# A change to a kernel

A Trainium2 kernel in raw Bass. Each change is traced through the code before it is run; then its result is given, and at the end why.

## The inputs

The reference program's inputs, by name, type and shape:

~~~text
x: float32 [4, 512, 512]
ctx_1024: float32 [4, 512, 256]
L0_attn_w_qkv: float32 [512, 1536]
L0_attn_w_o: float32 [512, 512]
L0_xattn_in_proj_w: float32 [512, 256]
L0_xattn_conv_w: float32 [512, 4]
L0_xattn_conv_b: float32 [512]
L0_xattn_x_proj_w: float32 [48, 512]
L0_xattn_dt_proj_w: float32 [512, 16]
L0_xattn_dt_proj_b: float32 [512]
L0_xattn_A_log: float32 [512, 16]
L0_xattn_D: float32 [512]
L0_ffn_w_fc: float32 [2048, 512]
L0_ffn_w_proj: float32 [512, 2048]
~~~

## The kernel

This version passes the check below. Parts that the changes do not touch are left out, as marked.

~~~python
from contextlib import ExitStack
import concourse.bass as bass
from concourse import mybir
F32 = mybir.dt.float32
F32R = mybir.dt.float32r
BF16 = mybir.dt.bfloat16
ALU = mybir.AluOpType
ACT = mybir.ActivationFunctionType
AX = mybir.AxisListType
P = 128
B, L, DM = 4, 512, 512
NH, HD = 16, 32
HALF = HD // 2
DC, DS, DR, TAPS = 256, 16, 16, 4
FF = 4 * DM
LT = L // P
ET = DM // P
KD = DM // P
KC = DC // P
FT = FF // P
SCALE = float(HD) ** -0.5
EPS = 1e-5
EPS_Q = 1e-6
Q_B = 128.0
MASKED = -1e30
SLOTS = B * 8
SUBS = 4
CH = 256
XF = 7
P_AT = [0, 512, 1024, 896]
P_W = 1280
TICKS = 12
POOL_CH = (1, 3)
def schedule():
    out = []
    def at(slot, tick, *items):
        out.extend((TICKS * slot + tick, item) for item in items)
    def mixer(s):
        if s < SLOTS:
            for k in range(SUBS):
                j = SUBS * s + k
                at(s, 3 * k - 3, ("exp", j), ("dbu", j))
                at(s, 3 * k, ("scan", j))
                at(s, 3 * k + 1, ("ch", j))
                at(s, 3 * k + 3.2, ("y", j))
            at(s, 13, ("yacc", s))
            if s:
                at(s, -12, ("stack", s))
            for n in range(5):
                at(s, n, ("s", s, n))
                at(s, 6.5 + n, ("t", s, n))
            at(s, 5.5, ("mt", s))
            at(s, 12.5, ("pv", s))
            if s % 2:
                n = s // 2
                at(s, 13.2, ("zt", n))
                at(s, 15.5, ("zb", n))
                at(s, 16.6, ("norm", n))
    def before(b):
        s = 8 * (b - 1)
        if b == 0:
            for t in range(LT):
                at(-8, 2 * t, ("xload", b, t), ("ln1a", b, t))
                at(-8, 2 * t + 2, ("ln1b", b, t))
            at(-8, 0, ("cload", b))
            for et in range(ET):
                at(-7, 3 * et, ("inproj", b, et))
                at(-6, et, ("silu", b, et))
            at(-6, 6, ("xproj", b))
            at(-6, 8, *[("bcload", b, 0, k) for k in range(SUBS)])
            times = {"rot": [(-5, 0), (-4, 0), (0, 2), (0, 7)], "dt": [(-4, -4), (-4, 9), (1, 3), (2, 0)],
                     "v": [(-2, 0), (-2, 3), (1, 6), (2, 3)]}
            at(-3, 3, ("stack", 0))
            gap = 3
        else:
            if b == 1:
                loads = [(0, 4), (0, 4.1), (2, 4.2), (2, 5.2)]
                sums = [(1, 8), (1, 9), (2, 4.5), (2, 5.5)]
                turns = [(2, 4), (2, 5), (2, 6), (2, 7)]
            else:
                loads = [(-1, 4), (-1, 4.1), (0, 10.6), (1, 1.6)]
                sums = [(0, 8 + 3 * t) for t in range(LT)]
                turns = [(0, 10 + 3 * t) for t in range(LT)]
            for t in range(LT):
                at(s + loads[t][0], loads[t][1], ("xload", b, t))
                at(s + sums[t][0], sums[t][1], ("ln1a", b, t))
                at(s + turns[t][0], turns[t][1], ("ln1b", b, t))
            at(s, 0, ("cload", b))
            for et in range(ET):
                slot, tick = ((1, 10), (2, 5), (3, 5), (4, 5))[et]
                at(s + slot, tick, ("inproj", b, et))
                at(s + 4, 9 + 0.5 * et, ("silu", b, et))
            at(s + 5, 0, ("xproj", b))
            for k in range(SUBS):
                at(s + 7, 3 * k + 3, ("bcload", b, 0, k))
            times = {"rot": [(2, 8), (3, 8), (4, 8), (6, 2)], "dt": [(5, 9), (6, 10), (7, 5), (8, 11)],
                     "v": [(7, 0), (7, 8), (8, 1), (8, 4)]}
            gap = 6
        for n, (slot, tick) in enumerate(times["rot"]):
            slot += s if b else 0
            second = tick + (gap if b == 0 else (6, 6, 8, 3)[n])
            at(slot, tick, ("rot", b, n, 0))
            at(slot, second, ("rot", b, n, 1))
            at(slot, second + 1.5, ("hi", b, n))
            at(slot, second + 2.2, ("lo", b, n))
        for et, (slot, tick) in enumerate(times["dt"]):
            slot += s if b else 0
            at(slot, tick, ("dt", b, et))
            at(slot, tick + 1.8, ("delta", b, et))
        for n, (slot, tick) in enumerate(times["v"]):
            at(slot + (s if b else 0), tick, ("v", b, n // 2, n % 2))
        for k in range(SUBS):
            at(8 * b + 3, 3 * k + 3, ("bcload", b, 1, k))
    def after(b):
        s = 8 * (b + 1)
        at(s, 0, ("resid", b))
        for n, (slot, tick) in enumerate(((0, 8), (1, 2), (1, 8), (2, 2))):
            at(s + slot, tick, ("wo", b, n // 2, n % 2))
        at(s + 2, 4, ("ln2a", b))
        at(s + 2, 6, ("ln2b", b))
        for et in range(ET):
            at(s + 4, 9.1 + 0.5 * et, ("gate", b, et))
            at(s + 5 + et // 2, (5.5, 10)[et % 2], ("yt", b, et))
        at(s + 7, 0, ("x2store", b))
    def weights():
        for w, start in ((0, TICKS * (SLOTS - 7)), (1, TICKS * SLOTS)):
            at(0, start, ("fwload", w))
            step = (5, 1.5)[w]
            for c in range(4):
                at(0, start + (12, 7)[w] + step * c, ("wsum", w, c))
            begin = start + (12, 7)[w] + 4 * step
            at(0, begin, ("wtot", w))
            for c in range(4):
                at(0, begin + 2 + (6, 2.5)[w] * c, ("tern", w, c))
    def feed_forward(t):
        s = SLOTS + 1 + t
        at(max(s - 3, SLOTS), 0, ("fxload", t))
        if t == 0:
            at(SLOTS, 1.2, ("xa", t), ("xb", t), ("xc", t))
        else:
            at(s - 2, 3.6, ("xa", t))
            at(s - 2, 5.6, ("xb", t))
            at(s - 2, 7.6, ("xc", t))
        at(s - 1, 8.5, ("xt", t))
        for n in range(4):
            at(s, 2 * n, ("fc", t, n))
            at(s + 1, 2 * n + 1, ("ht", t, n))
        at(s, 8.6, ("hstat", t))
        at(s, 9.4, ("hnmr", t))
        for h in range(2):
            at(s, 9.6 + 0.7 * h, ("hn", t, h))
            at(s, 12 + 0.4 * h, ("hq", t, h))
        at(s, 11.7, ("hscale", t))
        at(s + 1, 9, ("proj", t))
    for s in range(SLOTS):
        mixer(s)
    for b in range(B):
        before(b)
        after(b)
    weights()
    for t in range(B * LT):
        feed_forward(t)
    return out
LAG = {
    "pe": {"ln1b": 0.6, "zt": 0.6},
    "act": {"ln1b": 1.2, "inproj": 0.6, "xproj": 0.6, "dt": 0.6, "v": 0.8, "mt": 0.3, "t": 0.5, "zb": 0.6,
            "xt": 0.6, "fc": 1.2, "ht": 0.9},
    "dve": {"s": 0.5, "inproj": 1.2, "rot": 0.8, "wo": 0.9, "gate": 0.5, "yt": 0.6, "zt": 1.2,
            "wtot": 0.6, "xt": 1.2, "fc": 2.0, "ht": 1.5, "hn": 0.8, "proj": 3.2},
    "pool": {"ln1a": 0.1, "ln2a": 0.4, "xa": 0.1, "xb": 0.1, "hstat": 0.1},
    "sp": {"xproj": 1.0, "lo": 0.5, "proj": 4.0},
}
def order(engine):
    lag = LAG[engine]
    return [item for _, item in sorted(((t + lag.get(i[0], 0), i) for t, i in schedule()), key=lambda x: x[0])]
ORDER = {engine: order(engine) for engine in LAG}
def chunk_uses():
    holds, number, last = [], {}, {}
    for item in ORDER["pe"]:
        kind, *a = item
        if kind not in ("rot", "v", "wo"):
            continue
        key = (kind, a[0], a[1])
        if key not in number:
            number[key] = len(holds)
            holds.append(a[1] + {"rot": 0, "v": 4, "wo": 6}[kind])
        last[number[key]] = item
    return holds, number, last
CHUNK, CHUNK_OF, LAST_USER = chunk_uses()
LOAD_AFTER = {item: c + 2 for c, item in LAST_USER.items() if c + 2 < len(CHUNK)}
EMPTIED_BY = {"ln1b": "act", "inproj": "act", "xproj": "act", "dt": "act", "v": "act", "zb": "act",
              "rot": "dve", "wo": "dve", "yt": "dve", "zt": "dve", "wtot": "dve"}
TASK = {item: n for n, item in enumerate(x for x in ORDER["pe"] if x[0] in EMPTIED_BY)}
FREED = {}
for _who in ("act", "dve"):
    for _n, _item in enumerate(x for x in ORDER[_who] if EMPTIED_BY.get(x[0]) == _who):
        FREED[TASK[_item]] = (_who, _n + 1)
TURNS = [x for x in ORDER["pe"] if x[0] in ("xt", "ht")]
assert all([x for x in ORDER[e] if x[0] in ("xt", "ht")] == TURNS for e in ("act", "dve"))
TURN = {item: n for n, item in enumerate(TURNS)}
SCRATCH = {x[:3]: n for n, x in enumerate(x for x in ORDER["dve"] if x[0] in ("lo", "delta"))}
SCRATCH.update({("rot" if k[0] == "lo" else "dt", *k[1:]): n for k, n in list(SCRATCH.items())})
def scratch_after(item):
    return SCRATCH[item] + 1
def layer_kernel(nc, t_in, out):
    sems = {}
    with ExitStack() as ctx:
        base = [(nc.sbuf_base + 31) // 32 * 32]
        def sb(name, shape, dt=F32):
            size = 4 if dt in (F32, F32R) else 2
            n = size
            for d in shape[1:]:
                n *= d
            at = base[0]
            base[0] += (n + 31) // 32 * 32
            assert base[0] <= nc.sbuf_usable_end, (name, base[0], nc.sbuf_usable_end)
            return nc.alloc_sbuf_tensor_at(name, shape, dt, offset=at)
        def sem(name):
            sems[name] = ctx.enter_context(nc.semaphore(name))
            return sems[name]
        ident = sb("ident", [P, P])
        ones = sb("ones", [P, P])
        neg_half = sb("neg_half", [P, 4])
# ... lines 224 to 284 left out
        c_bc = sb("c_bc", [P, 8, L])
        q_st = sb("q_st", [P, 2, 2, L], F32R)
        k_st = sb("k_st", [P, 2, 2, L], F32R)
        u = sb("u", [P, ET, L])
        delta = sb("delta", [P, ET, L])
        du = sb("du", [P, ET, L])
        da = sb("da", [P, 2, 2, L])
        hb = sb("hb", [P, 3, 2, L])
        v_sb = sb("v_sb", [P, LT, DM])
        p_t = sb("p_t", [P, 2, P_W])
        base[0] = late
        raw.append(sb("raw_pr", [P, 4, FF]))
        base[0] = late
        t_pr = sb("t_pr", [P, FT, DM], F32R)
        xf = sb("xf", [P, XF, DM])
        xq = sb("xq", [P, 2, DM])
        xq_hi = sb("xq_hi", [P, 2, KD, P], F32R)
        xq_lo = sb("xq_lo", [P, 2, KD, P], F32R)
        h_sb = sb("h_sb", [P, 2, FF])
        hq_hi = sb("hq_hi", [P, FT, P], F32R)
        hq_lo = sb("hq_lo", [P, FT, P], F32R)
        y_out = sb("y_out", [P, 2, DM])
        ps = ctx.enter_context(nc.psum_tensor("ps", [P, 8, 512], F32))
        M = [ps[:, 0, :], ps[:, 1, :]]
        R = [ps[:, 2 + n, :] for n in range(3)]
        O_B, Z_B = ps[:, 5, :], ps[:, 6, :]
        Y_B = ps[:, 7, :]
        UP = [ps[:, 2, :], ps[:, 3, :]]
        TR = [ps[:, 4, :], ps[:, 7, :]]
        DOWN = [ps[:, 5, :], ps[:, 6, :]]
        qk_d = nc.dram_tensor("qk_d", [B, 2, NH, 4, HALF, L], F32, kind="Internal").ap()
        bc_d = nc.dram_tensor("bc_d", [B, 2 * DS, L], F32, kind="Internal").ap()
        x2_d = nc.dram_tensor("x2_d", [B, LT, P, DM], F32, kind="Internal").ap()
        consts_in = sem("consts_in")
        w_in = [sem(f"w_in{i}") for i in range(2)]
        x_in_s = [sem(f"x_in{i}") for i in range(2)]
        ctx_in_s = sem("ctx_in_s")
        stack_in = [sem(f"stack_in{i}") for i in range(2)]
        bc_in = [sem(f"bc_in{i}") for i in range(SUBS)]
        resid_in = sem("resid_in")
        hl_stored = sem("hl_stored")
        bc_stored = sem("bc_stored")
        x2_stored = sem("x2_stored")
        pool_set = sem("pool_set")
        a_exp = sem("a_exp")
        a_ready = sem("a_ready")
        pick_ready = sem("pick_ready")
        m_full = sem("m_full")
        m_free = {"act": sem("m_free_act"), "dve": sem("m_free_dve")}
        ln1_var = sem("ln1_var")
        ln1_rstd = sem("ln1_rstd")
        ln1_done = sem("ln1_done")
        conv_done = sem("conv_done")
        u_ready = sem("u_ready")
        sp_ready = sem("sp_ready")
        delta_ready = sem("delta_ready")
        du_ready = sem("du_ready")
        scratch_free = sem("scratch_free")
        rot_done = sem("rot_done")
        hi_ready = sem("hi_ready")
        da_ready = sem("da_ready")
        dbu_ready = sem("dbu_ready")
        scan_done = sem("scan_done")
        ch_done = {"dve": sem("ch_done_dve"), "pool": sem("ch_done_pool")}
        y_done = sem("y_done")
        yacc_done = sem("yacc_done")
        s_full = sem("s_full")
        max_done = sem("max_done")
        m_row_ready = sem("m_row_ready")
        t_full = sem("t_full")
        p_ready = sem("p_ready")
        pv_done = sem("pv_done")
        z_copied = sem("z_copied")
        norm_done = sem("norm_done")
        ln2_var = sem("ln2_var")
        ln2_rstd = sem("ln2_rstd")
        ln2_ready = sem("ln2_ready")
        gate_ready = sem("gate_ready")
        gated = sem("gated")
        act_own = sem("act_own")
        dve_own = sem("dve_own")
        fw_in = [sem("fw_in0"), sem("fw_in1")]
        wsum_ready = sem("wsum_ready")
        tern_done = sem("tern_done")
        xf_in = [sem(f"xf_in{i}") for i in range(XF)]
        fx_var = sem("fx_var")
        fx_pow = sem("fx_pow")
        xq_done = sem("xq_done")
        tr_full = sem("tr_full")
        tr_hi = sem("tr_hi")
        tr_free = sem("tr_free")
        fc_full = sem("fc_full")
        gelu_done = sem("gelu_done")
        fh_var = sem("fh_var")
        fh_pow = sem("fh_pow")
        fh_nmr = sem("fh_nmr")
        hn_done = sem("hn_done")
        hq_done = sem("hq_done")
        proj_full = sem("proj_full")
        y_ready = sem("y_ready")
        y_stored = [sem("y_stored0"), sem("y_stored1")]
        CONSTS = [
            (ident, t_in["ident"]), (pick_f, t_in["pick"]), (in_w, t_in["in_w"]), (small, t_in["small"]),
            (xp_w, t_in["xp_w"]), (dt_w, t_in["dt_w"]), (cos, t_in["cos"]), (sin, t_in["sin"]),
        ]
        ALL_CONSTS = 16 * len(CONSTS)
        def sub(j):
            return j // 32, j // 16 % 2, j // 4 % 4, j % 4
        def freed(eng, n):
            if n >= 2:
                who, count = FREED[n - 2]
                eng.wait_ge(m_free[who], count)
        def emptied(eng, n):
            who, count = FREED[n]
            eng.wait_ge(m_free[who], count)
        def wait_ch(eng, j):
            mine = "pool" if j % SUBS in POOL_CH else "dve"
            eng.wait_ge(ch_done[mine], sum((i % SUBS in POOL_CH) == (mine == "pool") for i in range(j + 1)))
        def ring_free(r):
            if r >= 3:
                p, n = divmod(r - 3, 11)
                if n < 5:
                    nc.tensor.wait_ge(max_done, 5 * p + n + 1)
                elif n == 5:
                    nc.tensor.wait_ge(m_row_ready, p + 1)
                else:
                    nc.tensor.wait_ge(p_ready, 5 * p + n - 5)
        def slots_over(eng):
            eng.wait_ge(t_full, 5 * SLOTS)
            eng.wait_ge(pv_done, SLOTS)
            eng.wait_ge(y_done, SUBS * SLOTS)
            eng.wait_ge(yacc_done, SLOTS)
        class Own:
            def __init__(self, eng, s):
                self.eng, self.s, self.n = eng, s, 0
            def done(self, ins):
                ins.then_inc(self.s, 1)
                self.n += 1
            def settle(self):
                self.eng.wait_ge(self.s, self.n)
        S_UNITS = [[(0, 3, 0)], [(0, 2, 0), (0, 0, 384)], [(1, 3, 0)], [(1, 2, 0), (1, 0, 384)],
                   [(0, 1, 0), (1, 1, 256)]]
        T_UNITS = [[(0, 0, 0)], [(0, 1, 0), (0, 3, 384)], [(1, 0, 0)], [(1, 1, 0), (1, 3, 384)],
# ... lines 428 to 430 left out
        def _(sp):
            for dst, src in CONSTS:
                sp.dma_start(dst[:], src).then_inc(consts_in, 16)
            def load_chunk(c):
                sp.dma_start(w_ring[:, c % 2], t_in["w_attn"][CHUNK[c]]).then_inc(w_in[c % 2], 16)
            load_chunk(0)
            load_chunk(1)
            for item in ORDER["sp"]:
# ... lines 439 to 496 left out
                elif kind == "fwload":
# ... lines 498 to 503 left out
                    else:
                        sp.wait_ge(dbu_ready, SUBS * SLOTS)
                        for k in range(2):
                            wait_ch(sp, SUBS * SLOTS - 1 - k)
                    for c in range(4):
                        sp.dma_start(raw[w][:, c, :], t_in[("w_fc", "w_pr")[w]][:, FF * c:FF * c + FF]).then_inc(fw_in[w], 16)
                elif kind == "fxload":
# ... lines 511 to 514 left out
                    else:
                        sp.wait_ge(t_full, 5 * SLOTS)
                    sp.dma_start(xf[:, t % XF, :], x2_d[t // LT, t % LT]).then_inc(xf_in[t % XF], 16)
                elif kind == "proj":
# ... lines 519 to 524 left out
        def _(pool):
# ... lines 526 to 535 left out
            for kind, *a in ORDER["pool"]:
                if kind == "dbu":
# ... lines 538 to 541 left out
                    if j >= 3:
                        pool.wait_ge(y_done, j - 2)
                    nc.gpsimd.tensor_tensor(hb[:, j % 3], du[:, et, :].unsqueeze(1).to_broadcast([P, 2, L]),
                                            b_bc[:, 2 * k:2 * k + 2, :], ALU.mult).then_inc(dbu_ready, 1)
                elif kind == "ch" and a[0] % SUBS in POOL_CH:
                    j, = a
                    k = j % SUBS
                    pool.wait_ge(scan_done, j + 1)
                    nc.gpsimd.tensor_tensor(hb[:, j % 3], hb[:, j % 3], c_bc[:, 2 * k:2 * k + 2, :], ALU.mult)\
                        .then_inc(ch_done["pool"], 1)
                elif kind == "ln1a":
# ... lines 553 to 557 left out
                elif kind == "ln2a":
                    b, = a
                    pool.wait_ge(ln2_var, b + 1)
                    nc.gpsimd.tensor_tensor(rstd2[:], ve2[:], neg_half[:], ALU.pow).then_inc(ln2_rstd, 1)
                elif kind in ("xa", "xb"):
                    t, = a
                    n = (kind == "xb")
                    pool.wait_ge(fx_var, 2 * t + n + 1)
                    nc.gpsimd.tensor_tensor(fx[:, t % 4, 2 + n:3 + n], fx[:, t % 4, 4 + n:5 + n],
# ... lines 567 to 573 left out
        def _(act):
# ... lines 575 to 579 left out
            for kind, *a in ORDER["act"]:
# ... lines 581 to 592 left out
                elif kind == "ln1b":
                    b, t = a
                    n = TASK[kind, b, t]
                    act.wait_ge(m_full, n + 1)
                    if b and t == 0:
                        act.wait_ge(m_full, TASK["v", b - 1, 1, 1] + 1)
                    nc.scalar.activation(xn_t[:, :, P * t:P * t + P], M[n % 2].rearrange("p (d k) -> p d k", d=KD),
# ... lines 600 to 680 left out
                elif kind == "zb":
                    g, = a
                    n = TASK[kind, g]
                    act.wait_ge(m_full, n + 1)
                    if g % 4 == 0 and g:
                        act.wait_ge(m_full, TASK["wo", g // 4 - 1, 1, 1] + 1)
                    nc.scalar.activation(o_t[:, g % 4, :], M[n % 2], ACT.Copy).then_inc(m_free["act"], 1)
# ... lines 688 to 717 left out
                elif kind == "hn":
# ... lines 719 to 721 left out
                    nc.scalar.activation(half, half, ACT.Identity, bias=fh[:, t % 4, 3:4],
                                         scale=fh[:, t % 4, 2:3]).then_inc(hn_done, 1)
        @block.tensor
        def _(pe):
            pe.wait_ge(consts_in, ALL_CONSTS)
            pe.wait_ge(pool_set, 10)
            def chunk_in(c):
                pe.wait_ge(w_in[c % 2], 16 * (c // 2 + 1))
            for kind, *a in ORDER["pe"]:
                if kind == "ln1b":
# ... lines 732 to 735 left out
                    for d in range(KD):
                        mm = nc.tensor.transpose(M[n % 2][:, P * d:P * d + P], x_in[:, i % 2, P * d:P * d + P],
                                                 ident[:])
                    mm.then_inc(m_full, 1)
                elif kind == "inproj":
# ... lines 741 to 744 left out
                    for d in range(KC):
                        mm = nc.tensor.matmul(M[n % 2], in_w[:, d, P * et:P * et + P], ctx_in[:, d, :],
                                              start=(d == 0), stop=(d == KC - 1))
                    mm.then_inc(m_full, 1)
                elif kind == "xproj":
# ... lines 750 to 753 left out
                    for et in range(ET):
                        mm = nc.tensor.matmul(M[n % 2][0:DR + 2 * DS, :], xp_w[:, et, :], u[:, et, :],
                                              start=(et == 0), stop=(et == ET - 1))
                    mm.then_inc(m_full, 1)
                elif kind == "dt":
# ... lines 759 to 761 left out
                    freed(pe, n)
                    nc.tensor.matmul(M[n % 2], dt_w[:, P * et:P * et + P], x_dbl[0:DR, :], start=True, stop=True)\
                        .then_inc(m_full, 1)
                elif kind == "rot":
# ... lines 766 to 771 left out
                    for d in range(KD):
                        mm = nc.tensor.matmul(M[task % 2], w_ring[:, c % 2, d, P * half:P * half + P],
                                              xn_t[:, d, :], start=(d == 0), stop=(d == KD - 1))
                    mm.then_inc(m_full, 1)
                elif kind == "v":
                    b, c, tt = a
                    wc = CHUNK_OF[kind, b, c]
                    n = TASK[kind, b, c, tt]
                    chunk_in(wc)
                    emptied(pe, TASK["ln1b", b, LT - 1])
                    freed(pe, n)
                    for m in range(2):
                        t = 2 * tt + m
                        for d in range(KD):
                            mm = nc.tensor.matmul(M[n % 2][:, CH * m:CH * m + CH], xn_t[:, d, P * t:P * t + P],
                                                  w_ring[:, wc % 2, d, :], start=(d == 0), stop=(d == KD - 1))
                    mm.then_inc(m_full, 1)
                elif kind == "s":
                    p, n = a
                    pe.wait_ge(stack_in[p % 2], 160 * (p // 2 + 1))
                    ring_free(11 * p + n)
                    bank = R[(11 * p + n) % 3]
                    for h, i, col in S_UNITS[n]:
                        w = P * (i + 1)
                        nc.tensor.matmul(bank[:, col:col + w], q_st[:, p % 2, h, P * i:P * i + P],
                                         k_st[:, p % 2, h, 0:w], start=True, stop=False)
                        mm = nc.tensor.matmul(bank[:, col + w - P:col + w], ident_b[:], mask_qk[:],
                                              start=False, stop=True)
                    mm.then_inc(s_full, 1)
                elif kind == "mt":
                    p, = a
                    pe.wait_ge(max_done, 5 * p + 5)
                    ring_free(11 * p + 5)
                    for i in range(LT):
                        mm = nc.tensor.transpose(R[(11 * p + 5) % 3][0:2, P * i:P * i + P], m_col[:, i, :], ident[:])
                    mm.then_inc(s_full, 1)
                elif kind == "t":
                    p, n = a
                    pe.wait_ge(m_row_ready, p + 1)
                    pe.wait_ge(pick_ready, 1)
                    ring_free(11 * p + 6 + n)
                    bank = R[(11 * p + 6 + n) % 3]
                    for h, jt, col in T_UNITS[n]:
                        w = L - P * jt
                        nc.tensor.matmul(bank[:, col:col + w], k_st[:, p % 2, h, P * jt:P * jt + P],
                                         q_st[:, p % 2, h, P * jt:L], start=True, stop=False)
                        nc.tensor.matmul(bank[:, col:col + P], ident_b[:], mask_kq[:], start=False, stop=False)
                        mm = nc.tensor.matmul(bank[:, col:col + w], pick[:, h, :], m_row[:, P * jt:L],
                                              start=False, stop=True)
                    mm.then_inc(t_full, 1)
                elif kind == "pv":
                    p, = a
                    b, sb_ = divmod(p, 8)
                    pe.wait_ge(p_ready, 5 * (p + 1))
                    emptied(pe, TASK["v", b, sb_ // 4, 1])
                    if p % 2 == 0 and p:
                        pe.wait_ge(norm_done, p // 2)
                    for jt in range(LT):
                        for h in range(2):
                            head = 2 * sb_ + h
                            rhs = p_t[:, h, P_AT[jt]:P_AT[jt] + L - P * jt]
                            for lhs, bank, quad in ((v_sb[:, jt, HD * head:HD * head + HD], O_B, 2 * (p % 2) + h),
                                                    (ones[:, 0:HD], Z_B, (2 * (p % 2) + h + 2) % 4)):
                                mm = nc.tensor.matmul(bank[HD * quad:HD * quad + HD, P * jt:L], lhs, rhs,
                                                      start=(jt == 0), stop=(jt == LT - 1))
                    mm.then_inc(pv_done, 1)
                elif kind == "y":
                    j, = a
                    wait_ch(pe, j)
                    if j % 4 == 0 and j:
                        pe.wait_ge(yacc_done, j // 4)
                    for m in range(2):
                        mm = nc.tensor.matmul(Y_B, ident[:], hb[:, j % 3, m, :], start=(j % 4 == 0 and m == 0),
                                              stop=(j % 4 == 3 and m == 1))
                    mm.then_inc(y_done, 1)
                elif kind == "wo":
                    b, c, tt = a
                    wc, n = CHUNK_OF[kind, b, c], TASK[(kind, *a)]
                    chunk_in(wc)
                    pe.wait_ge(norm_done, 4 * b + 4)
                    freed(pe, n)
                    for m in range(2):
                        t = 2 * tt + m
                        for g in range(KD):
                            mm = nc.tensor.matmul(M[n % 2][:, CH * m:CH * m + CH], o_t[:, g, P * t:P * t + P],
                                                  w_ring[:, wc % 2, g, :], start=(g == 0), stop=(g == KD - 1))
                    mm.then_inc(m_full, 1)
                elif kind == "zt":
                    g, = a
                    n = TASK[kind, g]
                    pe.wait_ge(z_copied, g + 1)
                    freed(pe, n)
                    for i in range(LT):
                        mm = nc.tensor.transpose(M[n % 2][:, P * i:P * i + P], z_sb[:, P * i:P * i + P], ident[:])
                    mm.then_inc(m_full, 1)
                elif kind == "zb":
                    g, = a
                    n = TASK[kind, g]
                    emptied(pe, TASK["zt", g])
                    freed(pe, n)
                    for i in range(LT):
                        for q in range(4):
                            mm = nc.tensor.matmul(M[n % 2][HD * q:HD * q + HD, P * i:P * i + P],
                                                  z_rec[:, i, q:q + 1].to_broadcast([P, HD]), ident[:],
                                                  start=True, stop=True)
                    mm.then_inc(m_full, 1)
                elif kind == "yt":
                    b, et = a
                    n = TASK[kind, b, et]
                    pe.wait_ge(gated, ET * b + et + 1)
                    freed(pe, n)
                    for lt in range(LT):
                        mm = nc.tensor.transpose(M[n % 2][:, P * lt:P * lt + P],
                                                 y_acc[:, b % 2, et, P * lt:P * lt + P], ident[:])
                    mm.then_inc(m_full, 1)
                elif kind == "wtot":
                    w, = a
                    n = TASK[kind, w]
                    pe.wait_ge(wsum_ready, 4 * (w + 1))
                    freed(pe, n)
                    nc.tensor.matmul(M[n % 2][:, 0:4], ones[:], w_sum[:, w, :], start=True, stop=True)\
                        .then_inc(m_full, 1)
                elif kind in ("xt", "ht"):
                    t = a[0]
                    tr = TURN[(kind, *a)]
                    if kind == "xt":
                        pe.wait_ge(xq_done, t + 1)
                        src = xq[:, t % 2, :]
                    else:
                        pe.wait_ge(hq_done, 2 * t + a[1] // 2 + 1)
                        src = h_sb[:, t % 2, 512 * a[1]:512 * a[1] + 512]
                    if tr >= 2:
                        pe.wait_ge(tr_free, tr - 1)
                    else:
                        pe.wait_ge(p_ready, 5 * SLOTS)
                        pe.wait_ge(yacc_done, SLOTS)
                    for d in range(4):
                        mm = nc.tensor.transpose(TR[tr % 2][:, P * d:P * d + P], src[:, P * d:P * d + P], ident[:])
                    mm.then_inc(tr_full, 1)
                elif kind == "fc":
                    t, n = a
                    pe.wait_ge(tr_free, TURN["xt", t] + 1)
                    pe.wait_ge(tern_done, 8)
                    if t or n >= 2:
                        pe.wait_ge(gelu_done, 4 * t + n - 1)
                    for d in range(KD):
                        for m, part in enumerate((xq_hi, xq_lo)):
                            mm = nc.tensor.matmul(UP[n % 2], part[:, t % 2, d, :], t_fc[:, d, 512 * n:512 * n + 512],
                                                  start=(d == 0 and m == 0), stop=(d == KD - 1 and m == 1))
                    mm.then_inc(fc_full, 1)
                elif kind == "proj":
                    t, = a
                    if t >= 2:
                        pe.wait_ge(y_ready, t - 1)
                    else:
                        pe.wait_ge(norm_done, SLOTS // 2)
                    pe.wait_ge(tern_done, 16)
                    pe.wait_ge(tr_free, TURN["ht", t, 3] + 1)
                    for k in range(FT):
                        for m, part in enumerate((hq_hi, hq_lo)):
                            mm = nc.tensor.matmul(DOWN[t % 2], part[:, k, :], t_pr[:, k, :],
                                                  start=(k == 0 and m == 0), stop=(k == FT - 1 and m == 1))
                    mm.then_inc(proj_full, 1)
        @block.vector
        def _(dve):
            own = Own(dve, dve_own)
            v = nc.vector
            dve.wait_ge(consts_in, ALL_CONSTS)
            dve.wait_ge(pool_set, 10)
            dve.wait_ge(a_exp, 1)
            v.tensor_scalar(a_neg[:], a_neg[:], -1.0, None, ALU.mult).then_inc(a_ready, 1)
            def scales(f, w):
                own.done(v.reciprocal(f[:, 9:10], f[:, 8:9]))
                own.done(v.tensor_scalar(f[:, 12:13], f[:, 8:9], gam_q[:, w:w + 1], None, ALU.mult))
                own.settle()
                own.done(v.tensor_scalar(f[:, 10:11], f[:, 9:10], Q_B, None, ALU.mult))
                own.settle()
            for kind, *a in ORDER["dve"]:
                if kind == "scan":
                    j, = a
                    dve.wait_ge(da_ready, j + 1)
                    dve.wait_ge(dbu_ready, j + 1)
                    h = hb[:, j % 3].rearrange("p a n -> p (a n)")
                    v.tensor_tensor_scan(h, da[:, j % 2].rearrange("p a n -> p (a n)"), h, 0.0, ALU.mult, ALU.add)\
                        .then_inc(scan_done, 1)
                elif kind == "ch":
                    j, = a
                    k = j % 4
                    if k in POOL_CH:
                        continue
                    dve.wait_ge(scan_done, j + 1)
                    v.tensor_tensor(hb[:, j % 3], hb[:, j % 3], c_bc[:, 2 * k:2 * k + 2, :], ALU.mult)\
                        .then_inc(ch_done["dve"], 1)
                elif kind == "yacc":
                    n, = a
                    b, half, et = n // 8, n // 4 % 2, n % 4
                    dve.wait_ge(y_done, 4 * n + 4)
                    y = y_acc[:, b % 2, et, :]
                    if half == 0:
                        if b >= 2:
                            dve.wait_ge(m_full, TASK["yt", b - 2, et] + 1)
                        ins = v.scalar_tensor_tensor(out=y, in0=u[:, et, :], scalar=d_skip[:, et, :], in1=Y_B,
                                                     op0=ALU.mult, op1=ALU.add)
                    else:
                        dve.wait_ge(yacc_done, n - 3)
                        ins = v.tensor_tensor(y, y, Y_B, ALU.add)
                    ins.then_inc(yacc_done, 1)
                elif kind == "ln1a":
                    b, t = a
                    i = LT * b + t
                    dve.wait_ge(x_in_s[i % 2], 16 * (i // 2 + 1))
                    own.settle()
                    own.done(v.bn_stats(stats[:, i % 2], x_in[:, i % 2, :]))
                    own.settle()
                    own.done(v.bn_aggr(mv[:, i % 2], stats[:, i % 2]))
                    own.settle()
                    v.tensor_scalar(mv[:, i % 2, 1:2], mv[:, i % 2, 1:2], EPS, None, ALU.add).then_inc(ln1_var, 1)
                elif kind == "ln1b":
                    b, t = a
                    i = LT * b + t
                    dve.wait_ge(ln1_rstd, i + 1)
                    v.tensor_scalar(x_in[:, i % 2, :], x_in[:, i % 2, :], mv[:, i % 2, 0:1], rstd[:, i % 2],
                                    ALU.subtract, ALU.mult).then_inc(ln1_done, 1)
                elif kind == "inproj":
                    b, et = a
                    i = ET * b + et
                    emptied(dve, TASK[kind, b, et])
                    for tap in range(TAPS - 1):
                        if tap:
                            dve.wait_ge(conv_done, 3 * i + tap)
                        v.scalar_tensor_tensor(out=u[:, et, :], in0=x_pad[:, tap:tap + L],
                                               scalar=conv_w[:, et, tap:tap + 1], in1=u[:, et, :],
                                               op0=ALU.mult, op1=ALU.add).then_inc(conv_done, 1)
                elif kind == "delta":
                    b, et = a
                    i = ET * b + et
                    dve.wait_ge(sp_ready, i + 1)
                    if b:
                        dve.wait_ge(da_ready, 32 * (b - 1) + 16 + 4 * et + 4)
                        dve.wait_ge(dbu_ready, 32 * (b - 1) + 16 + 4 * et + 4)
                    d = delta[:, et, :]
                    own.done(v.tensor_scalar(d, tmp[:, 1, :], 1.0, 1.0, ALU.add, ALU.subtract))
                    own.settle()
                    own.done(v.tensor_tensor(d, tmp[:, 1, :], d, ALU.subtract))
                    own.settle()
                    own.done(v.tensor_tensor(d, d, tmp[:, 2, :], ALU.add))
                    own.settle()
                    own.done(v.scalar_tensor_tensor(out=d, in0=tmp[:, 0, :], scalar=0.0, in1=d,
                                                    op0=ALU.max, op1=ALU.add))
                    own.settle()
                    dve.wait_ge(u_ready, i + 1)
                    v.tensor_tensor(du[:, et, :], d, u[:, et, :], ALU.mult).then_inc(du_ready, 1)
                    v.tensor_scalar(tmp[:, 0, 0:1], d[:, 0:1], 1.0, None, ALU.mult).then_inc(delta_ready, 1)
                    dve.wait_ge(delta_ready, i + 1)
                    v.tensor_copy(tmp[:, 1, 0:1], tmp[:, 0, 0:1]).then_inc(scratch_free, 1)
                elif kind == "rot" and a[2] == 0:
                    b, n, _ = a
                    task = TASK[(kind, *a)]
# ... lines 1030 to 1034 left out
                elif kind == "rot":
# ... lines 1036 to 1044 left out
                    dve.wait_ge(m_free["dve"], FREED[task][1])
                    v.tensor_tensor(tmp[:, 1, :], tmp[:, 1, :], tmp[:, 2, :], ALU.add).then_inc(rot_done, 1)
                elif kind == "lo":
                    b, n = a
# ... lines 1049 to 1079 left out
                elif kind == "wo":
# ... lines 1081 to 1084 left out
                    dst = xr[:, 2 * tt:2 * tt + 2, CH * c:CH * c + CH]
                    v.tensor_tensor(dst, M[n % 2].rearrange("p (t n) -> p t n", t=2), dst, ALU.add)\
                        .then_inc(m_free["dve"], 1)
                elif kind == "ln2a":
# ... lines 1089 to 1095 left out
                    own.settle()
                    v.tensor_scalar(ve2[:], mv2[:, :, 1], EPS, None, ALU.add).then_inc(ln2_var, 1)
                elif kind == "ln2b":
                    b, = a
# ... lines 1100 to 1108 left out
                elif kind == "yt":
# ... lines 1110 to 1112 left out
                    dst = xr[:, :, P * et:P * et + P]
                    v.tensor_tensor(dst, M[n % 2].rearrange("p (t n) -> p t n", t=LT), dst, ALU.add)\
                        .then_inc(m_free["dve"], 1)
                elif kind == "wsum":
                    w, c = a
                    dve.wait_ge(fw_in[w], 64)
                    v.tensor_reduce(w_sum[:, w, c:c + 1], raw[w][:, c, :], AX.X, ALU.add, apply_absolute_value=True)\
                        .then_inc(wsum_ready, 1)
                elif kind == "wtot":
# ... lines 1122 to 1124 left out
                    dve.wait_ge(m_full, n + 1)
                    v.tensor_reduce(g, M[n % 2][:, 0:4], AX.X, ALU.add).then_inc(m_free["dve"], 1)
                    emptied(dve, n)
                    own.done(v.tensor_scalar(g, g, 1.0 / (DM * FF), None, ALU.mult))
                    own.settle()
                    own.done(v.tensor_scalar(thr[:, w:w + 1], g, EPS_Q, 0.5, ALU.add, ALU.mult))
                    own.done(v.tensor_scalar(nthr[:, w:w + 1], g, EPS_Q, -0.5, ALU.add, ALU.mult))
                    own.done(v.tensor_scalar(gam_q[:, w:w + 1], g, 1.0 / Q_B, None, ALU.mult))
                    own.settle()
                elif kind == "tern":
# ... lines 1135 to 1141 left out
                    v.scalar_tensor_tensor(out=dst, in0=raw[w][:, c, :], scalar=thr[:, w:w + 1], in1=low[:],
                                           op0=ALU.is_gt, op1=ALU.subtract).then_inc(tern_done, 1)
                elif kind == "xa":
                    t, = a
                    f = fx[:, t % 4]
# ... lines 1147 to 1151 left out
                    own.settle()
                    v.tensor_scalar(f[:, 4:5], f[:, 1:2], EPS, None, ALU.add).then_inc(fx_var, 1)
                elif kind == "xb":
                    t, = a
                    f = fx[:, t % 4]
                    dve.wait_ge(fx_pow, 2 * t + 1)
                    own.done(v.tensor_scalar(f[:, 6:7], f[:, 1:2], f[:, 2:3], f[:, 2:3], ALU.mult, ALU.mult))
                    own.settle()
                    v.tensor_scalar(f[:, 5:6], f[:, 6:7], EPS_Q, None, ALU.add).then_inc(fx_var, 1)
                elif kind == "xc":
                    t, = a
                    f, x = fx[:, t % 4], xq[:, t % 2, :]
# ... lines 1164 to 1195 left out
                elif kind == "hstat":
# ... lines 1197 to 1200 left out
                    own.settle()
                    v.tensor_scalar(f[:, 4:5], f[:, 1:2], EPS_Q, None, ALU.add).then_inc(fh_var, 1)
                elif kind == "hnmr":
                    t, = a
# ... lines 1205 to 1223 left out
                elif kind == "proj":
# ... lines 1225 to 1228 left out
                    v.scalar_tensor_tensor(out=y_out[:, t % 2, :], in0=DOWN[t % 2], scalar=fh[:, t % 4, 12:13],
                                           in1=xf[:, t % XF, :], op0=ALU.mult, op1=ALU.add).then_inc(y_ready, 1)
def constants():
    import numpy as np
    pos = np.arange(L, dtype=np.float32)
    inv = (1.0 / np.float32(10000.0) ** (np.arange(0, HD, 2, dtype=np.float32) / np.float32(HD))).astype(np.float32)
    angle = np.tile((inv[:, None] * pos[None, :]).astype(np.float32), (P // HALF, 1))
    pick = np.zeros((2, 2, P), np.float32)
    pick[0, 0] = pick[1, 1] = 1.0
    return {
        "cos": np.cos(angle).astype(np.float32), "sin": np.sin(angle).astype(np.float32),
        "ident": np.eye(P, dtype=np.float32), "pick": pick,
    }
def kernel(**inputs):
# ... lines 1243 to 1246 left out
    def rows(w):
        return w.reshape(w.shape[0] // P, P, w.shape[1]).transpose(1, 0, 2)
# ... lines 1249 to 1258 left out
    def cols(m):
        return m.reshape(ET, P, -1).transpose(1, 0, 2)
# ... lines 1261 to 1276 left out
    t_in = {k[3:]: nc.dram_tensor(k, v.shape, mybir.dt.from_np(v.dtype), kind="ExternalInput").ap()
            for k, v in arrays.items()}
    out = nc.dram_tensor("out_y", (B, LT, P, DM), F32, kind="ExternalOutput").ap()
# ... lines 1280 to 1283 left out
~~~

## The check

Each version is built for the chip and then run in the instruction-level simulator with its race detector on. The run must end, and the outputs must be finite and agree with the reference within bounds. A version can fail by a data race, a semaphore race, a deadlock, NaN or inf, wrong values, a read of memory that it has not written, or a refusal by the build. The simulator fills memory that was never written with NaN and refuses most reads of bytes that still belong to an earlier tile.

## Change 1, to the kernel above

~~~diff
--- before.py
+++ after.py
@@ -42,8 +42,9 @@
                 at(s, 3 * k - 3, ("exp", j), ("dbu", j))
                 at(s, 3 * k, ("scan", j))
                 at(s, 3 * k + 1, ("ch", j))
-                at(s, 3 * k + 3.2, ("y", j))
-            at(s, 13, ("yacc", s))
+                at(s, 3 * k + 2.6, ("pair", j))
+                at(s, 3 * k + 4.2, ("y", j))
+            at(s, 14, ("yacc", s))
             if s:
                 at(s, -12, ("stack", s))
             for n in range(5):
@@ -136,7 +137,7 @@
         s = SLOTS + 1 + t
         at(max(s - 3, SLOTS), 0, ("fxload", t))
         if t == 0:
-            at(SLOTS, 1.2, ("xa", t), ("xb", t), ("xc", t))
+            at(SLOTS, 2.3, ("xa", t), ("xb", t), ("xc", t))
         else:
             at(s - 2, 3.6, ("xa", t))
             at(s - 2, 5.6, ("xb", t))
@@ -346,6 +347,7 @@
         dbu_ready = sem("dbu_ready")
         scan_done = sem("scan_done")
         ch_done = {"dve": sem("ch_done_dve"), "pool": sem("ch_done_pool")}
+        pair_done = sem("pair_done")
         y_done = sem("y_done")
         yacc_done = sem("yacc_done")
         s_full = sem("s_full")
@@ -837,13 +839,11 @@
                     mm.then_inc(pv_done, 1)
                 elif kind == "y":
                     j, = a
-                    wait_ch(pe, j)
+                    pe.wait_ge(pair_done, j + 1)
                     if j % 4 == 0 and j:
                         pe.wait_ge(yacc_done, j // 4)
-                    for m in range(2):
-                        mm = nc.tensor.matmul(Y_B, ident[:], hb[:, j % 3, m, :], start=(j % 4 == 0 and m == 0),
-                                              stop=(j % 4 == 3 and m == 1))
-                    mm.then_inc(y_done, 1)
+                    nc.tensor.matmul(Y_B, ident[:], hb[:, j % 3, 0, :], start=(j % 4 == 0), stop=(j % 4 == 3))\
+                        .then_inc(y_done, 1)
                 elif kind == "wo":
                     b, c, tt = a
                     wc, n = CHUNK_OF[kind, b, c], TASK[(kind, *a)]
@@ -962,6 +962,11 @@
                     dve.wait_ge(scan_done, j + 1)
                     v.tensor_tensor(hb[:, j % 3], hb[:, j % 3], c_bc[:, 2 * k:2 * k + 2, :], ALU.mult)\
                         .then_inc(ch_done["dve"], 1)
+                elif kind == "pair":
+                    j, = a
+                    wait_ch(dve, j)
+                    v.tensor_tensor(hb[:, j % 3, 0, :], hb[:, j % 3, 0, :], hb[:, j % 3, 1, :], ALU.add)\
+                        .then_inc(pair_done, 1)
                 elif kind == "yacc":
                     n, = a
                     b, half, et = n // 8, n // 4 % 2, n % 4
~~~

### Trace

1. The diff in order.
 - Schedule: adds `("pair", j)` at 3j+2.6 (j = 4s+k), moves `y` from 3j+3.2 to 3j+4.2, and moves `yacc` from 12s+13 to 12s+14.
 - Feed-forward: `xa, xb, xc` for t=0 move from 384+1.2 to 384+2.3.
 - A new semaphore `pair_done`.
 - PE `y`: waits on `pair_done` instead of `wait_ch`, and issues one matmul from `hb[:, j % 3, 0, :]` into `Y_B` (bank 7) instead of two.
 - Vector: a new branch waits `wait_ch(dve, j)`, adds half 1 of `hb[:, j%3]` into half 0, and increments `pair_done`.

2. Schedule, derived tables. `TASK` takes only kinds in `EMPTIED_BY`; `chunk_uses` takes rot, v and wo; `SCRATCH` takes lo and delta; `TURNS` takes xt and ht. None of them names pair, y or yacc, so their numbering stays. `pair` has no `LAG` entry, so its lag is 0 everywhere. Only the Vector chain is shown with a branch for it. Parts of the ACT, SP and Pool chains are left out, but kinds such as `scan` already pass through the printed PE chain with no branch.

3. Vector order around one j: scan j at 3j, ch j at 3j+1, pair j at 3j+2.6, scan j+1 at 3j+3. For j=0 the ticks are 0, 1, 2.6, 3. For j=1 (k=1, on Pool) scan is at 3, Pool ch at 4 and pair at 5.6. For j=127 scan is at 381, Pool ch at 382 and pair at 383.6. So pair always follows its own scan.

4. Can pair j see an unfinished product? `wait_ch(dve, j)` counts the i ≤ j of the same class.
 - j=0: `ch_done["dve"]` ≥ 1.
 - j=2: `ch_done["dve"]` ≥ 2.
 - j=1: `ch_done["pool"]` ≥ 1.
 - j=127: i with i%4 in (1,3) gives 64, so `ch_done["pool"]` ≥ 64.
 Each semaphore has one incrementing engine, one increment per item in rising j, so the count names item j. The Vector-owned case also matters: the Trainium skill's VectorE page says the drain does not make a same-engine read after write safe. Here the semaphore wait supplies it.

5. Who wrote half 1 and half 0? `dbu` writes both halves, `scan` runs over the flattened 1024 elements after `dbu_ready` ≥ j+1, and `ch` rewrites both after `scan_done` ≥ j+1. Pair comes after ch, so no byte is unwritten. The output is the same view as `in0`, element for element, with no shifted overlap. Both inputs are SBUF, fp32, [128, 512], starting at partition 0; quadrants agree and the engine may do this.

6. Is hb reused too soon? Pool `dbu` for j≥3 waits `y_done` ≥ j-2, meaning y(j-3) is done. Middle trip j=50: slot 50%3=2, last held by 47, wait 48. y(47) waited for `pair_done` ≥ 48, so pair(47), the only later reader of half 1, had completed. The PE itself no longer reads half 1. Both the read by pair and its write to half 0 are ordered before the refill.

7. The removed `wait_ch(pe, j)`: is its ordering lost? `pair_done` ≥ j+1 can only come after pair j, which waited for ch j. One engine makes the increments in order, so value j+1 has a single meaning. The chain ch → pair → y carries it.

8. Accumulation in bank 7. For a group j=4s..4s+3, start is true only at j=4s and stop at 4s+3; one matmul per j covers all 512 columns and 128 partitions. The first clears the bits and overwrites, the next three add. The sum is (h0+h1) over four subs, eight states, as before. The added sum is fp32, so only rounding order changes.

9. Bank 7 between engines. y(4s) waits `yacc_done` ≥ s, and yacc(s-1) waits `y_done` ≥ 4s. For s=1: yacc(0) at 14, y(4) at 16.2, y(3) at 13.2. Vector reads the bank only after four matmuls, and the PE returns only after the read. `TR[1]` is bank 7 too; its first use is behind `yacc_done` ≥ SLOTS (`tr >= 2` follows `tr_free`).

10. Deadlock across Pool and Vector? Pair j blocks Vector at 3j+2.6 for a Pool ch at 3j+1. Before it Pool may hold dbu j+1 at 3j, which waits y(j-2) at 3j-1.8 on PE, which waits pair(j-2) at 3j-3.4. That is earlier on Vector. Other Pool items (ln1a +0.1, ln2a +0.4, xa +0.1, xb +0.1, hstat +0.1) wait for Vector items at lower ticks than their own, so one ahead of 3j+1 never needs Vector beyond 3j+2.6.

11. Does the late y get stuck behind new PE neighbours? y(4s+3) is now at 12s+13.2, behind pv(s) at 12.5 and s(s+1, 1) at 13.
 - pv needs `p_ready` 5(s+1), whose ACT items end at 11, and for even p norm at 12p+4.6; both are earlier.
 - s(s+1,1): r = 11(s+1)+1, r-3 = 11s+9, so `p_ready` ≥ 5s+4, at tick 10.
 - A task with `freed` waits for an n-2 emptied at most 1.2 after its nominal tick. PE zt is at 13.8, after y, and Vector zt at 14.4, after yacc at 14. A rot or wo emptied past 14 would need a PE tick above 13.1 to 13.2 with another task still after it and before y; the printed times give none there.
 The y-to-yacc distance is 0.8 as before.

12. yacc one tick later: does anyone need it earlier? y(4(s+1)) is at 12s+16.2. For half 0, `u[:, et]` is read at slot et+1, tick 2; next-batch inproj comes at (1,10), (2,5), (3,5), (4,5), all later. Its ACT wait is left out. `gate` comes four slots after the batch's end, and its lines are also unseen. Half 1 waits `yacc_done` ≥ n-3, which Vector has produced four items before.

13. Was the move of xa/xb/xc needed, and does it suffice? yacc(31) is at 372+14 = 386. At the old 385.2 a Vector item waiting for `slots_over` would precede yacc(31) and never end. At 386.3 it follows. `slots_over` also asks t_full 160 (ticks up to 382.5), pv(31) at 384.5 and y(127) at 385.2; none needs Vector after 386.3. Which branch calls `slots_over` is left out. xa(1) at 387.6 still follows, so `fx_var` counts 1, 2, 3 keep their order, and Pool's +0.1 preserves it. xt(0) on PE is at 392.5, well after.

14. Late storage. `raw_pr` loads behind `dbu_ready` 128 and ch 126 and 127, the readers of the broadcast tensors, which pair does not touch. Anything laid over hb is guarded if it stands behind `y_done` 128 or `yacc_done` 32, each of which implies pair(127). No SBUF grows. One more semaphore keeps the list under a hundred, against the 256 on the core, of which some are reserved.

15. Weighing. The riskiest new access is pair's read of hb half 1, which no PE matmul follows any longer; `pe.wait_ge(pair_done, j + 1)` together with `pool.wait_ge(y_done, j - 2)` closes it. The riskiest ordering is yacc(31) against xa(0), closed by 386 < 386.3. Unseen waits on ACT and SP leave a small remainder. The forecast is that the version passes.

Verdict before the run: it passes the check (chance of passing: 92 in 100).

### Result

The version passed the check.

## Why change 1 passed

A near version deadlocked:

~~~text
DeadlockException: Deadlock detected!
simulate(): machine quiescent with 24 timeline(s) still parked — deadlock:
  core 0 I-12399: parked on SemWait { wait: SyncWait { sync_type: semaphore, id: 141, ant_name: Some("yacc_done"), wait_mode: sem_ge_imm, wait_value: Some(32), wait_reg: None }, receive_overhead_ns: 7 }
  core 0 I-1636: parked on SemWait { wait: SyncWait { sync_type: semaphore, id: 168, ant_name: Some("fx_var"), wait_mode: sem_ge_imm, wait_value: Some(3), wait_reg: None }, receive_overhead_ns: 35 }
[cut]
~~~

From that version to this one:

~~~diff
--- before.py
+++ after.py
@@ -138,5 +138,5 @@
         at(max(s - 3, SLOTS), 0, ("fxload", t))
         if t == 0:
-            at(SLOTS, 1.2, ("xa", t), ("xb", t), ("xc", t))
+            at(SLOTS, 2.3, ("xa", t), ("xb", t), ("xc", t))
         else:
             at(s - 2, 3.6, ("xa", t))
~~~

The change moves `yacc` to slot tick 14, so yacc(31), the last increment of `yacc_done`, stands at 12·31 + 14 = 386 in the Vector order. `slots_over` waits `eng.wait_ge(yacc_done, SLOTS)`, that is 32. Vector runs its stream in order, so a Vector item that waits there must follow yacc(31). `at(SLOTS, 2.3, ("xa", t), ("xb", t), ("xc", t))` puts these items at 386.3.

The near version had 1.2, or 385.2. Its message shows one instruction parked on `yacc_done` ≥ 32 and another on `fx_var` ≥ 3. By `pool.wait_ge(fx_var, 2 * t + n + 1)`, the value 3 is Pool's wait for xa(1). Pool had therefore passed its waits for 1 and 2, so xa(0) and xb(0) had made their increments. The blocked Vector item is then likely xc(0), whose lines are left out. The message names no engine. The rule comes from the code and the message: a queue must not wait for an increment that stands later in itself.

The new sum is safe by `wait_ch(dve, j)`, `pe.wait_ge(pair_done, j + 1)` and `pool.wait_ge(y_done, j - 2)`: products finish before pair j, pair j before y(j), and y(j-3) before the slot is refilled. A single matmul then accumulates the pair sum in bank 7.

The trace in hindsight. The forecast was right. Step 13 decided it, with 386 against 385.2 and 386.3; steps 4, 6, 7 and 9 close the new accesses. Step 13 rested on left-out lines for the caller of `slots_over`. Step 15 names xa(0) as the item set against yacc(31); the `fx_var` ≥ 3 in the message points likely to xc(0), which has the same tick. Steps 12, 14 and 15 left waits of ACT and SP and the overlaid storage open; the pass settles them for the simulator only, and no run on a chip is shown.

To carry over. When a change delays the last increment of a semaphore in a tick-sorted schedule, compare its new tick with that of every item on the same engine that waits for the full count, and move those items behind it.
